# A change to a kernel

A Trainium2 kernel in raw Bass. Each change is traced through the code before it is run; then its result is given, and at the end why.

## The inputs

The reference program's inputs, by name, type and shape:

~~~text
L0_attn_x: float32 [16, 256, 128]
L0_attn_Wq: float32 [128, 128]
L0_attn_Wk: float32 [128, 128]
L0_attn_Wv: float32 [128, 128]
L0_attn_Wo: float32 [128, 128]
L0_attn_bo: float32 [128]
L0_ffn_weight_q: int8 [128, 128]
L0_ffn_weight_scale: float32 [128]
L0_ffn_bias: float32 [128]
L1_attn_Wq: float32 [128, 128]
L1_attn_bq: float32 [128]
L1_attn_Wk: float32 [128, 128]
L1_attn_bk: float32 [128]
L1_attn_Wv: float32 [128, 128]
L1_attn_bv: float32 [128]
L1_attn_W0: float32 [128, 128]
L1_attn_b0: float32 [128]
L1_ffn_W1: float32 [512, 128]
L1_ffn_b1: float32 [512]
L1_ffn_W2: float32 [128, 512]
L1_ffn_b2: float32 [128]
L2_attn_Wq: float32 [128, 128]
L2_attn_bq: float32 [128]
L2_attn_Wk: float32 [128, 128]
L2_attn_bk: float32 [128]
L2_attn_Wv: float32 [128, 128]
L2_attn_bv: float32 [128]
L2_attn_Wo: float32 [128, 128]
L2_attn_bo: float32 [128]
L2_ffn_Wg: float32 [128, 32]
L2_ffn_W1: float32 [32, 128, 64]
L2_ffn_W2: float32 [32, 64, 128]
L2_ffn_W3: float32 [32, 128, 64]
L2_ffn_Ws1: float32 [128, 128]
L2_ffn_Ws2: float32 [128, 128]
L2_ffn_Ws3: float32 [128, 128]
L3_attn_Wq: float32 [128, 1024]
L3_attn_bq: float32 [1024]
L3_attn_Wk: float32 [128, 1024]
L3_attn_bk: float32 [1024]
L3_attn_Wv: float32 [128, 1024]
L3_attn_bv: float32 [1024]
L3_attn_Wo: float32 [1024, 128]
L3_attn_bo: float32 [128]
L3_attn_gamma: float32 [64]
L3_attn_beta: float32 [64]
L3_ffn_norm_g: float32 [128]
L3_ffn_norm_b: float32 [128]
L3_ffn_slot_g: float32 [128]
L3_ffn_slot_b: float32 [128]
L3_ffn_scale: float32 [1]
L3_ffn_slot_embeds: float32 [16, 64, 128]
L3_ffn_Wg: float32 [16, 128, 256]
L3_ffn_bg: float32 [16, 256]
L3_ffn_Wu: float32 [16, 128, 256]
L3_ffn_bu: float32 [16, 256]
L3_ffn_Wd: float32 [16, 256, 128]
L3_ffn_bd: float32 [16, 128]
~~~

## The kernel

This version passes the check below. Parts that the changes do not touch are left out, as marked.

~~~python
from contextlib import ExitStack
import numpy as np
import concourse.bass as bass
from concourse import mybir
F32 = mybir.dt.float32
F32R = mybir.dt.float32r
BF16 = mybir.dt.bfloat16
I8 = mybir.dt.int8
U32 = mybir.dt.uint32
ALU = mybir.AluOpType
ACT = mybir.ActivationFunctionType
AX = mybir.AxisListType
P = 128
D = 128
B, N = 16, 256
T = B * N
NT = T // P
TB = N // P
CH = 512
# ... lines 20 to 25 stand in the diff
    for d in (HD8, D):
        inv = (np.float32(1.0) / np.power(np.float32(10000.0), np.arange(0, d, 2, dtype=np.float32) / np.float32(d)))
        ang = pos * inv.astype(np.float32)[None, :]
        for f in (np.cos, np.sin):
            t = np.repeat(f(ang).astype(np.float32), 2, axis=1)
            out.append(np.tile(t, (1, D // d)).T)
    return out
def const_columns():
    p = np.arange(P)
    c = {"ident": np.eye(P)}
# ... lines 36 to 42 stand in the diff
    c["future0"] = np.where(k[None, :] > p[:, None], -25.0, 0.0)
    c["future1"] = np.where(p[None, :] > p[:, None], -25.0, 0.0)
    own = np.zeros((P, TB, 8))
    for t in range(TB):
        own[p, t, (t * P + p) // 32] = 1.0
    c["own1"] = (1.0 + own).reshape(P, TB * 8)
    c["block"] = (p[:, None] // 32) == np.arange(4)[None, :]
    c["expert"] = np.tile(np.arange(32), (P, 1))
    sel = np.zeros((P, 16, P))
    for pair in range(16):
        for m in range(P):
# ... lines 54 to 74 stand in the diff
        where[k] = (at, v.shape[1])
        at += v.shape[1]
    return where, at
class Signal:
    def __init__(self, nc, name):
        self.sem, self.base, self.end = nc.alloc_semaphore(name), 0, 0
# ... lines 81 to 85 left out
    def all(self):
        return self.sem, self.end
class Own:
    def __init__(self, nc, eng, name):
        self.eng, self.sem, self.n = eng, nc.alloc_semaphore(name), 0
# ... lines 91 to 94 left out
class Core:
    def __init__(self, nc):
        self.nc, self.signals = nc, {}
        self.ps = nc.alloc_psum_tensor("psum", [P, 8, BANK], F32)
        self.banks = [self.ps[:, i, :] for i in range(8)]
        self.dve_own = Own(nc, nc.vector, "dve_own")
        self.act_own = Own(nc, nc.scalar, "act_own")
        self.pool_own = Own(nc, nc.gpsimd, "pool_own")
    def steps(self, name, n):
        if name not in self.signals:
            self.signals[name] = Signal(self.nc, name)
        return self.signals[name].begin(n)
    def meet(self, *signals):
        for eng in (self.nc.tensor, self.nc.scalar, self.nc.vector, self.nc.gpsimd, self.nc.sync):
            for s in signals:
                eng.wait_ge(*s.all())
    def load(self, name, *pairs, eng=None):
        sem = self.nc.alloc_semaphore(f"{name}_landed")
        for dst, src in pairs:
            (eng or self.nc.sync).dma_start(dst, src).then_inc(sem, 16)
        return sem, 16 * len(pairs)
# ... lines 116 to 121 left out
def spread(v, n):
    return v.unsqueeze(2).to_broadcast((v.shape[0], v.shape[1], n))
def norm_tiles(c, name, src, dst, n, dstT=None, affine=None, groups=4, biases=(), landed=None, bias_landed=None):
    nc = c.nc
    pe, act, dve, pool = nc.tensor, nc.scalar, nc.vector, nc.gpsimd
    with ExitStack() as ctx:
        sb = lambda k, s: ctx.enter_context(nc.sbuf_tensor(f"{name}_{k}", s, F32))
# ... lines 129 to 133 left out
        banks = c.banks
# ... lines 135 to 139 left out
        def dve_program():
            for i in range(groups + 1):
                if i < groups:
                    w = slice(i * g, i * g + g)
                    if landed:
                        dve.wait_ge(*landed[i])
# ... lines 146 to 157 left out
                if i >= 1:
                    for k in range((i - 1) * g, i * g):
                        if dst is None and k >= slots:
                            dve.wait_ge(*turned((k - slots) // 4))
                        dve.tensor_scalar(ring[:, k % slots, :], src[:, k, :], mv[:, k, 0:1], rs[:, k:k + 1],
                                          ALU.subtract, ALU.mult).then_inc(normed.sem, 1)
        def act_program():
            nc.scalar.preload_act_table_set("natural_log_exp_and_others")
            def root(i):
# ... lines 167 to 169 left out
                act.activation(rs[:, w], rs[:, w], ACT.Exp, scale=-0.5).then_inc(rooted.sem, 1)
            for i in range(groups + 1):
                if i < groups:
                    root(i)
                if i >= 1 and turns:
                    for q in range((i - 1) * g // 4, i * g // 4):
                        act.wait_ge(*turned(q))
                        act.copy(dstT[:, q * CH:(q + 1) * CH], banks[q % 4][:, :]).then_inc(moved.sem, 1)
# ... lines 178 to 201 left out
        dve_program()
        act_program()
        pool_program()
        pe_program()
# ... lines 206 to 232 stand in the diff
        for n, k in enumerate("qkvo"):
            pe.transpose(c.banks[4][:, n * D:(n + 1) * D], w0[k], c.ident)
        for n, k in enumerate("qk"):
            pe.matmul(c.banks[5][:, n * D:(n + 1) * D], w0[k], c.turn, start=True, stop=True)
# ... lines 237 to 253 stand in the diff
        act.copy(t.tmp[:, :, :], pair(c.banks[5], 2 * D)).then_inc(kept.sem, 1)
# ... lines 255 to 301 stand in the diff
        def project_v(b):
            pe.wait_ge(*turned_q(2 * b))
            for t in range(TB):
# ... lines 305 to 351 stand in the diff
                pe.wait_ge(*exped(2 * (p - 2) + 1))
            for t in range(TB):
                for e in range(2):
                    h = 2 * j + e
                    rows = slice(ROW * (h % 4), ROW * (h % 4) + ROW)
                    mm = pe.matmul(S(p, e)[:, t * N:(t + 1) * N], q[b % 2][rows, h // 4, t * P:(t + 1) * P],
                                   ks[b % 2][rows, h // 4, :], start=(t == 0 or not causal), stop=not causal,
                                   skip_group_check=causal)
            if causal:
                for e in range(2):
                    pe.matmul(S(p, e)[:, 0:N], c.mask400, c.future0, start=False, stop=True, skip_group_check=True)
                    mm = pe.matmul(S(p, e)[:, N + P:2 * N], c.mask400, c.future1, start=False, stop=True,
                                   skip_group_check=True)
            mm.then_inc(scored.sem, 1)
        def turn(p, e):
# ... lines 367 to 369 left out
            for kt in range(TB):
                for t in range(TB):
                    mm = pe.transpose(PT(e)[:, kt * N + t * P:kt * N + (t + 1) * P],
                                      Pr[:, p % 3, e, t, kt * P:(kt + 1) * P], c.ident)
            mm.then_inc(turned.sem, 1)
        def weigh(p):
            b, j = divmod(p, PB)
            if j == 0:
# ... lines 378 to 390 stand in the diff
                beside.pe_step(j)
            background(0, j)
        for p in range(NP + 6):
            b, j = divmod(p, PB)
            if 2 <= p < NP + 2:
# ... lines 396 to 403 left out
            if 2 <= p < NP + 2:
                weigh(p - 2)
    def dve_program():
        def rope_turn(b, j):
            k = "qk"[j]
# ... lines 409 to 434 stand in the diff
            if e == 0:
                dve.wait_ge(*scored(p))
            if p >= 4:
                dve.wait_ge(*exped(2 * (p - 4) + e))
# ... lines 439 to 445 left out
        def move_odd(p):
            dve.wait_ge(*turned(2 * p + 1))
            if p >= 2:
                dve.wait_ge(*weighed(p - 2))
            dve.tensor_copy(PTs[p % 2][:, 1, :, :], PT(1).rearrange("p (k n) -> p k n", k=TB)).then_inc(odd.sem, 1)
        def add(b):
            dve.wait_ge(*through(b))
# ... lines 453 to 465 stand in the diff
        for j in range(steps):
            if beside:
                beside.dve_step(j)
            background(0, j)
        for p in range(NP + 6):
# ... lines 471 to 475 left out
            if p < NP:
                maxima(p, 0)
                maxima(p, 1)
            if b + 1 < B:
                background(b + 1, j)
# ... lines 481 to 492 stand in the diff
                act.wait_ge(*turned(2 * (p - 3) + e))
            if p >= 4 and e == 0:
                act.wait_ge(*inverted(p - 4))
            for t in range(TB):
                ins = act.activation(Pr[:, p % 3, e, t, :], S(p, e)[:, t * N:(t + 1) * N], ACT.Exp,
                                     bias=nm[:, p % 4, e, t:t + 1], accum_out=rsum[:, p % 4, e, t:t + 1])
            ins.then_inc(exped.sem, 1)
        def move_even(p):
            act.wait_ge(*turned(2 * p))
# ... lines 502 to 531 stand in the diff
            if b or j:
                pool.wait_ge(*parted(2 * b + j - 1))
            pool.tensor_tensor(rot[:, :], t1[:, :], t2[:, :], ALU.add).then_inc(rotated.sem, 1)
# ... lines 535 to 542 stand in the diff
                if p:
                    if e == 0:
# ... lines 545 to 556 stand in the diff
class Int8:
    G, ROUND = 4, 12582912.0
    NG = NT // 4
    steps = NG + 2
    def __init__(self, c, sb, x, xn, wq8, wscale):
        self.c, self.x, self.xn, self.wq8, self.wscale = c, x, xn, wq8, wscale
        G, NG = self.G, self.NG
        self.wf, self.wT = sb("wf", [P, D]), sb("wT", [P, D], BF16)
        self.amax, self.xs, self.xi, self.shift = sb("amax", [P, NT]), sb("xscale", [P, NT]), sb("xinv", [P, NT]), sb("shift", [P, 1])
        self.xq = [sb(f"xq{i}", [P, G, D]) for i in range(2)]
        self.xqT = [sb(f"xqT{i}", [P, G, P], BF16) for i in range(2)]
        self.ys = [sb(f"y{i}", [P, G, D]) for i in range(2)]
        self.w_cast, self.w_turned, self.w_kept = (c.steps(f"int8_{k}", 1) for k in ("cast", "wT", "kept"))
        self.rounded, self.turned, self.moved = (c.steps(f"int8_{k}", NG) for k in ("rounded", "turned", "moved"))
        self.made, self.scaled, self.added = (c.steps(f"int8_{k}", NG) for k in ("made", "scaled", "added"))
        self.ends = (self.made, self.added)
    def dve_step(self, g):
        c, dve, G = self.c, self.c.nc.vector, self.G
        if g == 0:
# ... lines 576 to 582 left out
            dve.tensor_copy(self.wT[:, :], c.banks[3][:, 0:P]).then_inc(self.w_kept.sem, 1)
# ... lines 584 to 593 left out
    def pe_step(self, g):
        c, pe, G = self.c, self.c.nc.tensor, self.G
# ... lines 596 to 606 left out
        if 2 <= g < self.steps:
# ... lines 608 to 611 left out
            else:
                pe.wait_ge(*self.w_kept(0))
# ... lines 614 to 616 left out
            mm.then_inc(self.made.sem, 1)
    def act_step(self, g):
        c, act, G = self.c, self.c.nc.scalar, self.G
        if 1 <= g <= self.NG:
            j = g - 1
            act.wait_ge(*self.turned(j))
            if j >= 2:
                act.wait_ge(*self.made(j - 2))
            act.activation(self.xqT[j % 2][:, :, :], c.banks[j % 2][:, :].rearrange("p (t q) -> p t q", t=G), ACT.Identity,
                           bias=self.shift[:, 0:1]).then_inc(self.moved.sem, 1)
        if 2 <= g < self.steps:
            j = g - 2
            act.wait_ge(*self.made(j))
            if j >= 2:
                act.wait_ge(*self.added(j - 2))
            for t in range(G):
                k = j * G + t
                ins = act.activation(self.ys[j % 2][:, t, :], c.banks[2 + j % 2][:, t * P:(t + 1) * P], ACT.Identity,
                                     scale=self.xs[:, k:k + 1])
            ins.then_inc(self.scaled.sem, 1)
    def pool_step(self, g):
        pool, G = self.c.nc.gpsimd, self.G
        if 2 <= g < self.steps:
# ... lines 640 to 643 left out
            pool.tensor_tensor(xk, xk, y, ALU.add).then_inc(self.added.sem, 1)
def ffn_ternary(c, name, x, xnT, w1, b1, w2):
# ... lines 646 to 648 left out
    FT = F // P
    NG = NCH * FT
    ROUND = 12582912.0
    with ExitStack() as ctx:
        sb = lambda k, s, dt=F32: ctx.enter_context(nc.sbuf_tensor(f"{name}_{k}", s, dt))
        tern = sb("tern", [P, F])
        w1T, w2T = sb("w1T", [P, FT, P]), sb("w2T", [P, FT, P])
        part, tot, inv = sb("part", [P, 1]), sb("tot", [P, 1]), sb("inv", [P, 1])
        h = [sb(f"h{i}", [P, FT, CH]) for i in range(2)]
        summed, spread_ = c.steps("summed", 2), c.steps("spread", 2)
        rounded, turned, kept = c.steps("rounded", 2), c.steps("turned", 2), c.steps("kept", 2)
        made, gelued = c.steps("made", NG), c.steps("gelued", NG)
        out, added = c.steps("out", NCH), c.steps("added", NCH)
        def dve_program():
            for i, (wsrc, wdst) in enumerate(((w1.rearrange("p t d -> p (t d)"), w1T), (w2, w2T))):
                dve.tensor_reduce(part[:, :], wsrc, AX.X, ALU.add, apply_absolute_value=True).then_inc(summed.sem, 1)
# ... lines 665 to 673 left out
                dve.tensor_copy(wdst[:, :, :], c.banks[6][:, :].rearrange("p (t d) -> p t d", t=FT)).then_inc(kept.sem, 1)
            for ch in range(NCH):
                dve.wait_ge(*out(ch))
                xs = x[:, ch * 4:(ch + 1) * 4, :]
                dve.tensor_tensor(xs, xs, c.banks[4 + ch % 2].rearrange("p (t d) -> p t d", d=D),
                                  ALU.add).then_inc(added.sem, 1)
        def pe_program():
            for i in range(2):
                pe.wait_ge(*summed(i))
                pe.matmul(c.banks[7][:, 0:1], c.ones, part[:, :], start=True, stop=True).then_inc(spread_.sem, 1)
# ... lines 684 to 687 left out
            pe.wait_ge(*kept.all())
# ... lines 689 to 716 left out
def chunk_attention(c, name, x, xnT, w, bcol, bv, own1, block):
# ... lines 718 to 722 left out
    scale = float(np.float32(1.0) / np.sqrt(np.float32(D)))
    with ExitStack() as ctx:
        sb = lambda k, s, dt=F32: ctx.enter_context(nc.sbuf_tensor(f"{name}_{k}", s, dt))
        q, k = [sb(f"q{i}", [P, CH]) for i in range(2)], [sb(f"k{i}", [P, CH]) for i in range(2)]
        V = [sb(f"v{i}", [P, CH // P, D]) for i in range(4)]
# ... lines 728 to 732 left out
        S, TR, X, Y, M = c.banks[0:2], c.banks[2], c.banks[3], c.banks[4], dict(zip("qkv", c.banks[5:8]))
        projected, qk_moved, v_moved = c.steps("projected", 3 * NCH), c.steps("qk", 2 * NCH), c.steps("v", NCH)
        scored, centred, exped = c.steps("scored", B), c.steps("centred", B), c.steps("exped", B)
        zed, scaled, summed, wide = (c.steps(f"{n}", B) for n in ("zed", "scaled", "summed", "wide"))
        turned, moved, mixed, comb = (c.steps(f"{n}", B) for n in ("turned", "moved", "mixed", "combined"))
        through, added = c.steps("through", B), c.steps("added", B)
# ... lines 739 to 886 left out
        sb = lambda k, s, dt=F32: ctx.enter_context(nc.sbuf_tensor(f"{name}_{k}", s, dt))
# ... lines 888 to 891 left out
        half = NT // 2
# ... lines 893 to 965 left out
def experts(c, name, x, xnT, weightT, w1, w3, w2, ws, sel):
# ... lines 967 to 970 left out
    NI = NCH * R
    with ExitStack() as ctx:
        sb = lambda k, s, dt=F32: ctx.enter_context(nc.sbuf_tensor(f"{name}_{k}", s, dt))
# ... lines 974 to 982 left out
        G, U, Wb, Y = c.banks[0:2], c.banks[2:4], c.banks[4:6], c.banks[6:8]
# ... lines 984 to 986 left out
        zeroed, w_high, w_low = c.steps("zeroed", 2), c.steps("w_high", len(groups)), c.steps("w_low", len(groups))
        split = c.steps("split", 1)
        next_cast, next_parted = c.steps("next_cast", 2 * NCH - 2), c.steps("next_parted", 2 * NCH - 2)
        made, silu, hid = (c.steps(f"{k}", NI) for k in ("made", "silu", "hid"))
        down, added = c.steps("down", NI), c.steps("added", NCH)
        down_cast, down_parted = c.steps("down_cast", 2), c.steps("down_parted", 2)
        rounded, parted = c.steps("rounded", NI), c.steps("parted", NI)
# ... lines 994 to 1129 left out
FK = F3 // P
HB = B // 2
EP = E3 // 2
def slot_dispatch(c, half, xl, xlT, seT, affine, slots, Ex, Dn, nm, z, zi):
# ... lines 1134 to 1137 left out
    L, TR, X = c.banks[0:3], c.banks[3:5], c.banks[5:7]
# ... lines 1139 to 1142 left out
    mixed, kept = c.steps("mixed", n), c.steps("gathered", n)
# ... lines 1144 to 1229 left out
    made, gelued, hid = (c.steps(f"{k}", E3 * FK) for k in ("made", "gelued", "hid"))
# ... lines 1231 to 1293 left out
    mixed, added = c.steps("mixed", n), c.steps("added", n)
# ... lines 1295 to 1369 left out
        sb = lambda k, s, dt=F32: ctx.enter_context(nc.sbuf_tensor(f"{name}_{k}", s, dt))
# ... lines 1371 to 1380 left out
        for half in range(2):
# ... lines 1382 to 1384 left out
def final_norms(c, x, xl, xnT, xlT, se, seT, bgu, bgT, buT, cols, sc, bias, landed):
    nc = c.nc
    pe, act, dve, pool = nc.tensor, nc.scalar, nc.vector, nc.gpsimd
    NG, g = 4, NT // 4
    EPS = 1e-5
    nk = E3 * FK
    GN, BN, GS, BS = (cols[:, k:k + 1] for k in range(4))
    with ExitStack() as ctx:
        sb = lambda k, s: ctx.enter_context(nc.sbuf_tensor(f"norms_{k}", s, F32))
# ... lines 1394 to 1532 left out
HP = H3 // 2
# ... lines 1534 to 1538 left out
    def __init__(self, c, sb, a, brow, gamma, beta):
        self.c, self.raw, self.brow, self.gamma, self.beta = c, None, brow, gamma, beta
        self.hi = {k: sb(f"whi_{k}", [P, INNER], F32R) for k in "qk"}
        self.lo = {k: sb(f"wlo_{k}", [P, INNER], F32R) for k in "qk"}
        self.mean = sb("w_mean", [P, 4, H3])
        self.g8, self.b8 = sb("gamma8", [P, 1]), sb("beta8", [P, 1])
        self.dram = [a[f"L3_attn_W{k}"] for k in "qkv"]
        self.wo_dram = a["L3_attn_Wo"].rearrange("(q p) o -> p q o", p=P)
        self.landed = [c.nc.alloc_semaphore(f"raw_{k}_landed") for k in "qk"]
        self.averaged, self.parted = c.steps("w_averaged", 4), c.steps("w_parted", 3)
    def load(self):
        sync = self.c.nc.sync
        sync.dma_start(self.raw, self.dram[0]).then_inc(self.landed[0], 16)
        sync.wait_ge(*self.parted(0))
        sync.dma_start(self.raw, self.dram[1]).then_inc(self.landed[1], 16)
# ... lines 1554 to 1573 left out
def iterated_attention(c, name, x, xnT, weights, brow, gamma, beta, store):
    nc = c.nc
    pe, act, dve, pool = nc.tensor, nc.scalar, nc.vector, nc.gpsimd
    O, M = c.banks[6][:, 0:N], c.banks[7]
    S = lambda p, e: c.banks[2 * (p % 2) + e]
    PT = lambda e: c.banks[4 + e]
    qslot = lambda u, s: (4 * u + s) % 3
    NPS = NU * ROUNDS
    pair = lambda u, s, hp: (u * STEPS + s) * GP + hp
    place = lambda p: (p // ROUNDS, p // GP % STEPS, p % GP)
    half = lambda e: slice(e * HD3, (e + 1) * HD3)
    with ExitStack() as ctx:
        sb = lambda k, s, dt=F32: ctx.enter_context(nc.sbuf_tensor(f"{name}_{k}", s, dt))
# ... lines 1587 to 1592 left out
        V = [sb(f"v{i}", [P, TB, GW]) for i in range(2)]
# ... lines 1594 to 1597 left out
        Pr = [sb(f"p{i}", [P, 2, TB, N]) for i in range(3)]
        PTs = [sb(f"pt{i}", [P, 2, TB, N]) for i in range(2)]
        nm, rsum, rinv = (sb(k, [P, 4, 2, TB]) for k in ("nm", "rsum", "rinv"))
        g8, b8, wo = weights.g8, weights.b8, sb("wo", [P, HP, 2, D], F32R)
# ... lines 1602 to 1617 left out
        scored, weighed, inverted = (c.steps(k, NPS) for k in ("scored", "weighed", "inverted"))
# ... lines 1619 to 1764 left out
        def act_program():
# ... lines 1766 to 1771 left out
            def lay(u, n):
                t = n % 2
                act.wait_ge(*turned_p(4 * u + n))
                if n >= 2 and u >= 2:
                    act.wait_ge(*diff_squared(2 * (u - 2)))
                elif n < 2:
                    act.wait_ge(*summed(4 * u + 2 + t))
                dst = qf(u, 0)[:, :, t * P:(t + 1) * P] if n >= 2 else kt_[t]
                gb = (gamma, beta) if n >= 2 else (g8[:, 0:1], b8[:, 0:1])
                src = M.rearrange("p (j n) -> p j n", n=P)
                act.activation(dst, src, ACT.Identity, bias=gb[1], scale=gb[0]).then_inc(affine.sem, 1)
# ... lines 1783 to 1789 left out
            def exps(p, e):
# ... lines 1791 to 1795 left out
                for t in range(TB):
                    ins = act.activation(Pr[p % 3][:, e, t, :], S(p, e)[:, t * N:(t + 1) * N], ACT.Exp,
                                         bias=nm[:, p % 4, e, t:t + 1], accum_out=rsum[:, p % 4, e, t:t + 1])
# ... lines 1799 to 1853 left out
        def dve_program():
            own = c.dve_own
            def add_bias(u, n):
# ... lines 1857 to 1862 left out
                dst = V[u % 2][:, t, :] if n >= 4 else wks[n // 2][:, t, :]
# ... lines 1864 to 1876 left out
            def split_q(u, t):
# ... lines 1878 to 1881 left out
                n_ = slice(t * P, (t + 1) * P)
                hi, lo, f = qh[qslot(u, 0)][:, :, n_], ql[qslot(u, 0)][:, :, n_], qf(u, 0)[:, :, n_]
# ... lines 1884 to 1921 left out
            def step_end(u, s):
                b, g = divmod(u, 2)
                dst = yT[s][:, b * N:(b + 1) * N]
                dve.wait_ge(*y_made(STEPS * u + s))
                if g == 0:
                    dve.tensor_copy(dst, M[:, 0:N]).then_inc(y_kept.sem, 1)
                else:
                    dve.wait_ge(*y_kept(STEPS * (u - 1) + s))
                    dve.tensor_tensor(dst, dst, M[:, 0:N], ALU.add).then_inc(y_kept.sem, 1)
            def split_v():
                dve.wait_ge(*v_in)
                own(dve.tensor_copy(whi["v"][:, :], v_raw))
                dve.tensor_tensor(wlo["v"][:, :], v_raw, whi["v"][:, :].bitcast(F32), ALU.subtract).then_inc(wv_split.sem, 1)
            def split_wo():
# ... lines 1936 to 1938 left out
                dve.tensor_tensor(wo[:, :, 1, :], raw3, wo[:, :, 0, :].bitcast(F32), ALU.subtract).then_inc(wo_split.sem, 1)
# ... lines 1940 to 1966 left out
            dve.wait_ge(*diff_squared.all())
# ... lines 1968 to 1970 left out
            dve.wait_ge(*y_kept.all())
# ... lines 1972 to 1988 left out
        def pool_program():
# ... lines 1990 to 1997 left out
            def scale(u, n):
                pool.wait_ge(*refined(2 * u + n // 2))
                w3 = wks[n // 2][:, n % 2, :].rearrange("p (h d) -> p h d", d=HD3)
                pool.tensor_tensor(w3, w3, spread(rs[:, n % 2, :], HD3), ALU.mult).then_inc(scaled.sem, 1)
            def split_k(u, t):
# ... lines 2003 to 2005 left out
                n_ = slice(t * P, (t + 1) * P)
                hi, lo = kh[u % 2][:, :, n_], kl[u % 2][:, :, n_]
                c.pool_own(pool.tensor_copy(hi, kt_[t]))
                pool.tensor_tensor(lo, kt_[t], hi.bitcast(F32), ALU.subtract).then_inc(k_split.sem, 1)
            def differ(u, s):
                pool.wait_ge(*pair_low(pair(u, s, GP - 1)))
                pool.tensor_tensor(qf(u, s)[:, :, :], qf(u, s + 1)[:, :, :], qf(u, s)[:, :, :], ALU.subtract).then_inc(differed.sem, 1)
            def norm(p, e):
# ... lines 2014 to 2016 left out
                pool.tensor_tensor(P3, P3, spread(rinv[:, p % 4, e, :], N), ALU.mult).then_inc(normed.sem, 1)
            def split_x(b):
                if b:
                    pool.wait_ge(*produced(12 * b - 1))
                f, hi, lo = xnT[:, b * N:(b + 1) * N], xhi[:, :], xlo[:, :]
                c.pool_own(pool.tensor_copy(hi, f))
                pool.tensor_tensor(lo, f, hi.bitcast(F32), ALU.subtract).then_inc(x_split.sem, 1)
# ... lines 2024 to 2048 left out
        def sp_program():
            for g in range(4):
                nc.sync.wait_ge(*result(g))
                store(g)
# ... lines 2053 to 2057 left out
        c.meet(result)
def program(nc, a, const, out):
    c = Core(nc)
    pe, act, dve, pool = nc.tensor, nc.scalar, nc.vector, nc.gpsimd
    with ExitStack() as ctx:
# ... lines 2063 to 2070 stand in the diff
        table = eb("table", [P, width])
        tab = lambda k: table[:, where[k][0]:where[k][0] + where[k][1]]
        c.ident, c.turn, c.ones = kept[:, 0, :], tab("turn"), kept[:, 1, :]
        xd = a["L0_attn_x"].rearrange("b (t p) d -> p (b t) d", p=P)
        kept_in = c.load("kept", (kept[:, 0, :], c.const("ident")), (kept[:, 1, :], c.const("ones")))
        x_in = [c.load(f"x{i}", (x[:, i * 8:(i + 1) * 8, :], xd[:, i * 8:(i + 1) * 8, :])) for i in range(4)]
        wsq, pairs = {}, []
# ... lines 2078 to 2087 left out
        bq, bk, b1 = eb("bq1", [P, 1]), eb("bk1", [P, 1]), eb("b1", [P, 4])
        pairs += [(bq[:, :], col(a["L1_attn_bq"])), (bk[:, :], col(a["L1_attn_bk"]))]
        pairs += [(b1[:, f:f + 1], col(a["L1_ffn_b1"][f * P:(f + 1) * P])) for f in range(4)]
        w1, w2 = eb("w1", [P, 4, D]), eb("w2", [P, 4 * P])
# ... lines 2092 to 2110 left out
                  (w1e[:, :, :], a["L2_ffn_W1"].rearrange("e d h -> d e h")),
                  (w3e[:, :, :], a["L2_ffn_W3"].rearrange("e d h -> d e h")),
                  (w2e[:, :, :], a["L2_ffn_W2"].rearrange("(q e) h d -> (e h) q d", e=2))]
        pairs.append((table[:, late:width], const[:, late:width]))
# ... lines 2115 to 2121 stand in the diff
            xn = xb("xn", [P, NT, D])
            norm_tiles(c, "norm0", x, xn, NT, xnT, biases=(rows["L0_attn_bo"][:, :], rows["L0_ffn_bias"][:, :]),
                       landed=x_in, bias_landed=small_in)
            masks = c.steps("masks_made", 1)
            for eng in (pe, act, dve, pool):
                eng.wait_ge(*table_in)
                eng.wait_ge(*small_in)
# ... lines 2129 to 2142 stand in the diff
        ffn_ternary(c, "tern", x, xnT, w1[:, :, :], b1, w2[:, :])
        for eng in (pe, act, dve, pool):
            eng.wait_ge(*experts_in)
        norm_tiles(c, "norm2", x, None, NT, xnT, biases=(w2l["L2_attn_bo"][:, :],))
        chunk_attention(c, "chunks", x, xnT, {k: w2l[f"L2_attn_W{k}"][:, :] for k in "qkvo"},
                        {k: w2l[f"L2_attn_b{k}"][:, 0:1] for k in "qk"}, w2l["L2_attn_bv"][:, :],
                        tab("own1"), tab("block"))
        with nc.sbuf_tensor("weightT", [NE2, T], F32) as weightT:
# ... lines 2151 to 2195 left out
        iterated_attention(c, "attn3", x, xnT, weights, {k: v[:, :] for k, v in b3.items()}, gam[:, 0:1], bet[:, 0:1], store)
        nc.sync.wait_ge(stored, 64)
def kernel(**inputs):
    import concourse.bacc as bacc
    from concourse.bass_utils import run_bass_kernel_spmd
# ... lines 2201 to 2207 stand in the diff
    program(nc, aps, aps["const"], out)
    r = run_bass_kernel_spmd(nc, [{f"in_{k}": v for k, v in arrays.items()}], core_ids=[0])
    return r.results[0]["out"]
~~~

## The check

Each version is built for the chip and then run in the instruction-level simulator with its race detector on. The run must end, and the outputs must be finite and agree with the reference within bounds. A version can fail by a data race, a semaphore race, a deadlock, NaN or inf, wrong values, a read of memory that it has not written, or a refusal by the build. The simulator fills memory that was never written with NaN and refuses most reads of bytes that still belong to an earlier tile.

## Change 1, to the kernel above

~~~diff
--- before.py
+++ after.py
@@ -20,6 +20,7 @@
 NCH = T // CH
 H8, HD8 = 16, 8
 BANK = 512
+QK_SCALE = (np.float32(1.0 / HD8), np.float32(1.0) / np.sqrt(np.float32(HD8)))
 def rope_tables():
     pos = np.arange(N, dtype=np.float32)[:, None]
     out = []
@@ -36,7 +37,14 @@
     turn = np.zeros((P, P))
     turn[p ^ 1, p] = np.where(p % 2 == 0, -1.0, 1.0)
     c["turn"] = turn
-    c["cos0"], c["sin0"], c["cos1"], c["sin1"] = rope_tables()
+    for layer, (cos, sin) in enumerate((rope_tables()[0:2], rope_tables()[2:4])):
+        c[f"cosk{layer}"], c[f"sink{layer}"] = cos, sin
+        c[f"cosq{layer}"], c[f"sinq{layer}"] = cos * QK_SCALE[layer], sin * QK_SCALE[layer]
+    f = np.arange(P)
+    head, d = f // HD8, f % HD8
+    perm = np.zeros((P, P))
+    perm[f, 32 * (head % 4) + HD8 * (head // 4) + d] = 1.0
+    c["perm"] = perm
     c["ones"] = np.ones((P, P))
     c["before"] = p[:, None] < p[None, :]
     k = np.arange(N)
@@ -54,21 +62,6 @@
             sel[2 * pair + m // 64::32, pair, m][0:2] = 1.0
     c["sel"] = sel.reshape(P, 16 * P)
     return {k: np.ascontiguousarray(v, dtype=np.float32) for k, v in c.items()}
-def stack_columns():
-    r = np.arange(P)
-    j, part, d = r // 32, r // HD8 % 4, r % HD8
-    stack = np.zeros((P, 4, 4, P))
-    kinds = (part < 2, part >= 2, part % 2 == 0, part % 2 == 1)
-    for n, on in enumerate(kinds):
-        for g in range(4):
-            stack[(32 * g + HD8 * j + d)[on], n, g, r[on]] = 1.0
-    dup = np.zeros((P, 4, P))
-    for g in range(4):
-        on = r % 32 < HD8
-        dup[(32 * g + HD8 * (r // 32) + r % 32)[on], g, r[on]] = 1.0
-    return {"stack": stack.reshape(P, -1).astype(np.float32), "dup": dup.reshape(P, -1).astype(np.float32)}
-def all_columns():
-    return const_columns() | stack_columns()
 def const_layout(columns):
     at, where = 0, {}
     for k, v in columns.items():
@@ -206,27 +199,24 @@
         c.meet(rooted, normed, scaled, turned, moved, biased)
 GQ8, ROW8 = 4, 32
 class Tiles8:
-    def __init__(self, sb):
+    def __init__(self, nc, sb):
+        self.spilled = [nc.dram_tensor(f"a8_spilled{i}", [ROW8, 2, GQ8, N], F32, kind="Internal") for i in range(2)]
         self.q, self.k = ([sb(f"a8_{k}{i}", [P, GQ8, N], F32R) for i in range(2)] for k in "qk")
         self.vz = [sb(f"a8_v{i}", [P, TB, H8 * ROW8]) for i in range(2)]
-        self.part_hi, self.part_lo = sb("a8_part_hi", [P, N], F32R), sb("a8_part_lo", [P, N], F32R)
-        self.stack = sb("a8_stack", [P, 4, GQ8, P], F32R)
+        self.part_hi, self.part_lo = ([sb(f"a8_part_{k}{i}", [P, N], F32R) for i in range(2)] for k in ("hi", "lo"))
+        self.spread = [sb(f"a8_spread{i}", [P, GQ8, N]) for i in range(2)]
         self.t1, self.t2, self.rot = (sb(f"a8_{k}", [P, N]) for k in ("t1", "t2", "rot"))
         self.Pr = sb("a8_p", [P, 3, 2, TB, N])
         self.PTs = [sb(f"a8_pt{i}", [P, 2, TB, N]) for i in range(2)]
         self.nm, self.rsum, self.rinv = (sb(f"a8_{k}", [P, 4, 2, TB]) for k in ("nm", "rsum", "rinv"))
-        self.oT = [sb(f"a8_oT{i}", [P, GQ8, N]) for i in range(2)]
+        self.oT = [sb(f"a8_oT{i}", [P, N]) for i in range(2)]
         self.w0, self.wr0, self.wr1 = sb("a8_w0", [P, 4, D]), sb("a8_wr0", [P, 2, D]), sb("a8_wr1", [P, 2, D])
         self.tmp, self.br1 = sb("a8_tmp", [P, 2, D]), sb("a8_br1", [P, 2])
-        self.wo = [sb(f"a8_wo{i}", [P, GQ8, D]) for i in range(2)]
-def prepare8(c, t, w0, w1, bias1):
+        self.wo = [sb(f"a8_wo{i}", [P, D]) for i in range(2)]
+def prepare8(c, t, w0, w1, bias1, perm):
     nc = c.nc
     pe, act, pool = nc.tensor, nc.scalar, nc.gpsimd
-    flat = t.Pr[:, :, :, :, :].rearrange("p i e t n -> p (i e t n)")
-    n_stack = 4 * GQ8 * P
-    stack_raw, dup_raw = flat[:, 0:n_stack], flat[:, n_stack:n_stack + GQ8 * P]
-    raw_in = c.load("stack", (stack_raw, c.const("stack")), (dup_raw, c.const("dup")))
-    made, kept, stack_cast, zeroed = c.steps("w_made", 2), c.steps("w_kept", 2), c.steps("stack_cast", 1), c.steps("v_zeroed", 2)
+    made, kept, zeroed = c.steps("w_made", 2), c.steps("w_kept", 2), c.steps("v_zeroed", 2)
     pair = lambda bank, at: bank[:, at:at + 2 * D].rearrange("p (k d) -> p k d", d=D)
     four = lambda bank: bank.rearrange("p (k d) -> p k d", d=D)
     def pe_program():
@@ -237,17 +227,12 @@
             mm = pe.transpose(c.banks[5][:, (2 + n) * D:(3 + n) * D], w1[k], c.ident)
         mm.then_inc(made.sem, 1)
         pe.wait_ge(*kept(0))
-        pe.wait_ge(*raw_in)
         for n, k in enumerate("qk"):
             pe.matmul(c.banks[6][:, n * D:(n + 1) * D], t.tmp[:, n, :], c.turn, start=True, stop=True)
             pe.matmul(c.banks[6][:, 2 * D + n:2 * D + n + 1], c.turn, bias1[k], start=True, stop=True)
-        for g in range(GQ8):
-            pe.matmul(c.banks[4][:, g * D:(g + 1) * D], dup_raw[:, g * P:(g + 1) * P], t.w0[:, 3, :], start=True, stop=True)
-            mm = pe.matmul(c.banks[5][:, g * D:(g + 1) * D], dup_raw[:, g * P:(g + 1) * P], w1["o"], start=True, stop=True)
-        mm.then_inc(made.sem, 1)
+        pe.matmul(c.banks[7][:, 0:D], perm, t.w0[:, 3, :], start=True, stop=True)
+        pe.matmul(c.banks[7][:, D:2 * D], perm, w1["o"], start=True, stop=True).then_inc(made.sem, 1)
     def act_program():
-        act.wait_ge(*raw_in)
-        act.copy(t.stack[:, :, :, :].rearrange("p a g m -> p (a g m)"), stack_raw).then_inc(stack_cast.sem, 1)
         act.wait_ge(*made(0))
         act.copy(t.w0[:, :, :], four(c.banks[4]))
         act.copy(t.wr0[:, :, :], pair(c.banks[5], 0))
@@ -255,47 +240,49 @@
         act.wait_ge(*made(1))
         act.copy(t.wr1[:, :, :], pair(c.banks[6], 0))
         act.copy(t.br1[:, :], c.banks[6][:, 2 * D:2 * D + 2])
-        act.copy(t.wo[0][:, :, :], four(c.banks[4]))
-        act.copy(t.wo[1][:, :, :], four(c.banks[5])).then_inc(kept.sem, 1)
+        for i in range(2):
+            ins = act.copy(t.wo[i][:, :], c.banks[7][:, i * D:(i + 1) * D])
+        ins.then_inc(kept.sem, 1)
     def pool_program():
         for v in t.vz:
             pool.memset(v[:, :, :], 0.0).then_inc(zeroed.sem, 1)
     pe_program()
     act_program()
     pool_program()
-    return kept.all(), stack_cast.all(), zeroed.all()
-def attention8(c, x, xnT, tiles, ready, w, wo4, rope, scale, bias, causal, beside=None):
+    return kept.all(), zeroed.all()
+def attention8(c, x, xnT, tiles, ready, w, wo, rope, bias, causal, beside=None):
     nc = c.nc
     pe, act, dve, pool, sp = nc.tensor, nc.scalar, nc.vector, nc.gpsimd, nc.sync
-    cos, sin = rope
     O, M = c.banks[6][:, 0:N], c.banks[7]
     S = lambda p, e: c.banks[2 * (p % 2) + e]
     PT = lambda e: c.banks[4 + e]
     GQ, ROW = GQ8, ROW8
     PB = H8 // 2
-    NP, NG = B * PB, B * GQ
-    q, ks, vz, part_hi, part_lo, stack = tiles.q, tiles.k, tiles.vz, tiles.part_hi, tiles.part_lo, tiles.stack
+    NP = B * PB
+    q, ks, vz, part_hi, part_lo, spreads = tiles.q, tiles.k, tiles.vz, tiles.part_hi, tiles.part_lo, tiles.spread
     t1, t2, rot, Pr, PTs, oT = tiles.t1, tiles.t2, tiles.rot, tiles.Pr, tiles.PTs, tiles.oT
     nm, rsum, rinv = tiles.nm, tiles.rsum, tiles.rinv
     bias_of = {k: (0.0 if bias is None else bias[k]) for k in ("q", "qr", "k", "kr")}
     steps = PB if beside is None else max(PB, beside.steps)
     projected, turned_q = c.steps("projected", 3 * B), c.steps("rope_turned", 2 * B)
     rotated, parted = c.steps("rope_added", 2 * B), c.steps("hi_lo_parted", 2 * B)
-    stacked, laid = c.steps("qk_stacked", 4 * B), c.steps("qk_laid", 4 * B)
+    away, landed, laid = c.steps("parts_away", 32 * 2 * B), c.steps("parts_landed", 32 * 2 * B), c.steps("qk_laid", 2 * B)
     v_ready = c.steps("v_parted", TB * B)
     scored, inverted, weighed = (c.steps(k, NP) for k in ("scored", "inverted", "weighed"))
     maxed, exped, normed, turned = (c.steps(k, 2 * NP) for k in ("maxed", "exped", "normed", "turned"))
     even, odd = c.steps("even_moved", NP), c.steps("odd_moved", NP)
-    out_moved, through, added = c.steps("out_moved", NG), c.steps("through_wo", B), c.steps("added", B)
+    out_moved, through, added = c.steps("out_moved", B), c.steps("through_wo", B), c.steps("added", B)
     def pe_program():
         for signal in ready:
             pe.wait_ge(*signal)
         def project(b, j):
             k = "qk"[j]
             if j:
-                pe.wait_ge(*laid(4 * b + 1))
+                pe.wait_ge(*v_ready(TB * b + TB - 1))
+            elif b >= 3:
+                pe.wait_ge(*added(b - 3))
             elif b:
-                pe.wait_ge(*laid(4 * b - 1))
+                pe.wait_ge(*turned_q(2 * b - 1))
             pe.matmul(M[:, 0:N], w[k], xnT[:, b * N:(b + 1) * N], start=True, stop=True)
             pe.matmul(M[:, N:2 * N], w[k + "r"], xnT[:, b * N:(b + 1) * N],
                       start=True, stop=True).then_inc(projected.sem, 1)
@@ -305,47 +292,26 @@
                 mm = pe.matmul(M[:, t * P:(t + 1) * P], xnT[:, b * N + t * P:b * N + (t + 1) * P],
                                w["v"], start=True, stop=True)
             mm.then_inc(projected.sem, 1)
-        def stack_up(b, j, half):
-            if half:
-                pe.wait_ge(*laid(4 * b + 2 * j))
-            elif j and b >= 2:
-                pe.wait_ge(*added(b - 2))
-            elif j == 0:
-                pe.wait_ge(*v_ready(TB * b + TB - 1))
-            pe.wait_ge(*parted(2 * b + j))
-            for g in (2 * half, 2 * half + 1):
-                for n_, pt in enumerate((part_hi, part_lo)):
-                    mm = pe.matmul(M[:, (g % 2) * N:(g % 2 + 1) * N], stack[:, 2 * j + n_, g, :], pt[:, :],
-                                   start=(n_ == 0), stop=(n_ == 1))
-            mm.then_inc(stacked.sem, 1)
         def through_wo(b):
             if b + 2 < B:
                 pe.wait_ge(*turned_q(2 * (b + 2) + 1))
-            elif b + 1 < B:
-                pe.wait_ge(*laid(4 * B - 1))
             else:
                 pe.wait_ge(*added(b - 1))
-            pe.wait_ge(*out_moved(GQ * b + GQ - 1))
+            pe.wait_ge(*out_moved(b))
             for t in range(TB):
-                for g in range(GQ):
-                    mm = pe.matmul(M[:, t * P:(t + 1) * P], oT[b % 2][:, g, t * P:(t + 1) * P], wo4[:, g, :],
-                                   start=(g == 0), stop=(g == GQ - 1))
+                mm = pe.matmul(M[:, t * P:(t + 1) * P], oT[b % 2][:, t * P:(t + 1) * P], wo, start=True, stop=True)
             mm.then_inc(through.sem, 1)
         def background(b, j):
             if j == 0:
                 project(b, 0)
             elif j == 1:
                 project_v(b)
-            elif j in (2, 3):
-                stack_up(b, 0, j - 2)
-            elif j == 4:
+            elif j == 2:
                 project(b, 1)
-            elif j in (6, 7):
-                stack_up(b, 1, j - 6)
         def scores(p):
             b, j = divmod(p, PB)
             if j == 0:
-                pe.wait_ge(*laid(4 * b + 3))
+                pe.wait_ge(*laid(2 * b + 1))
             if p == 0 and beside:
                 pe.wait_ge(*beside.scaled.all())
             if p >= 2:
@@ -378,13 +344,14 @@
                 pe.wait_ge(*v_ready(TB * b + TB - 1))
             pe.wait_ge(*even(p))
             pe.wait_ge(*odd(p))
-            if p >= 2 and p % 2 == 0:
-                pe.wait_ge(*out_moved(p // 2 - 1))
+            if j == 0 and b:
+                pe.wait_ge(*out_moved(b - 1))
             for kt in range(TB):
                 for e in range(2):
                     h = 2 * j + e
                     mm = pe.matmul(O[ROW * (h % 4):ROW * (h % 4) + ROW, :], vz[b % 2][:, kt, h * ROW:(h + 1) * ROW],
-                                   PTs[p % 2][:, e, kt, :], start=(kt == 0), stop=(kt == TB - 1))
+                                   PTs[p % 2][:, e, kt, :], start=(h < 4 and kt == 0), stop=(h >= H8 - 4 and kt == TB - 1),
+                                   skip_group_check=True)
             mm.then_inc(weighed.sem, 1)
         for j in range(steps):
             if beside:
@@ -409,26 +376,27 @@
             dve.wait_ge(*projected(3 * b + 2 * j))
             if b or j:
                 dve.wait_ge(*rotated(2 * b + j - 1))
+            cos, sin = rope[k]
             dve.scalar_tensor_tensor(out=t1[:, :], in0=M[:, 0:N], scalar=bias_of[k], in1=cos,
                                      op0=ALU.add, op1=ALU.mult)
             dve.scalar_tensor_tensor(out=t2[:, :], in0=M[:, N:2 * N], scalar=bias_of[k + "r"], in1=sin,
                                      op0=ALU.add, op1=ALU.mult).then_inc(turned_q.sem, 1)
         def hi_lo(b, j):
             dve.wait_ge(*rotated(2 * b + j))
-            if b or j:
-                dve.wait_ge(*stacked(4 * b + 2 * j - 1))
-            if j == 0:
-                c.dve_own(dve.tensor_scalar(rot[:, :], rot[:, :], scale, None, ALU.mult))
-            c.dve_own(dve.tensor_copy(part_hi[:, :], rot[:, :]))
-            dve.tensor_tensor(part_lo[:, :], rot[:, :], part_hi[:, :].bitcast(F32), ALU.subtract).then_inc(parted.sem, 1)
+            if b:
+                dve.wait_ge(*landed(32 * (2 * b + j - 1) - 1))
+            hi, lo = part_hi[j], part_lo[j]
+            c.dve_own(dve.tensor_copy(hi[:, :], rot[:, :]))
+            dve.tensor_tensor(lo[:, :], rot[:, :], hi[:, :].bitcast(F32), ALU.subtract).then_inc(parted.sem, 1)
         def lay_v(b, t):
             dve.wait_ge(*projected(3 * b + 1))
             if b >= 2:
                 dve.wait_ge(*weighed((b - 1) * PB - 1))
-            out = vz[b % 2][:, t, :].rearrange("p (h c) -> p h c", c=ROW)[:, :, 0:HD8]
-            src = M[:, t * P:(t + 1) * P].rearrange("p (h d) -> p h d", d=HD8)
+            width = H8 * ROW
+            out = bass.AP(tensor=vz[b % 2], offset=t * width, ap=[[TB * width, P], [4 * ROW + HD8, 4], [ROW, 4], [1, HD8]])
+            src = M[:, t * P:(t + 1) * P].rearrange("p (i r d) -> p i r d", r=4, d=HD8)
             if bias is not None:
-                dve.tensor_tensor(out, src, bias["v"].rearrange("p (h d) -> p h d", d=HD8), ALU.add).then_inc(v_ready.sem, 1)
+                dve.tensor_tensor(out, src, bias["v"].rearrange("p (i r d) -> p i r d", r=4, d=HD8), ALU.add).then_inc(v_ready.sem, 1)
             else:
                 dve.tensor_copy(out, src).then_inc(v_ready.sem, 1)
         def maxima(p, e):
@@ -453,13 +421,13 @@
             xs = x[:, b * TB:(b + 1) * TB, :]
             dve.tensor_tensor(xs, xs, M[:, 0:N].rearrange("p (t d) -> p t d", d=D), ALU.add).then_inc(added.sem, 1)
         def background(b, j):
-            if j in (0, 4):
-                rope_turn(b, j // 4)
+            if j in (0, 2):
+                rope_turn(b, j // 2)
             elif j == 1:
                 hi_lo(b, 0)
                 lay_v(b, 0)
                 lay_v(b, 1)
-            elif j == 5:
+            elif j == 3:
                 hi_lo(b, 1)
         for signal in ready:
             dve.wait_ge(*signal)
@@ -481,12 +449,11 @@
             if j == 5 and b:
                 add(b - 1)
     def act_program():
-        def lay(b, j, half):
-            act.wait_ge(*stacked(4 * b + 2 * j + half))
+        def lay(b, j):
+            act.wait_ge(*landed(32 * (2 * b + j + 1) - 1))
             if b >= 2:
                 act.wait_ge(*scored((b - 1) * PB - 1))
-            act.copy((q, ks)[j][b % 2][:, 2 * half:2 * half + 2, :],
-                     M.rearrange("p (g n) -> p g n", g=2)).then_inc(laid.sem, 1)
+            act.copy((q, ks)[j][b % 2][:, :, :], spreads[j][:, :, :]).then_inc(laid.sem, 1)
         def exps(p, e):
             act.wait_ge(*maxed(2 * p + e))
             if p >= 3:
@@ -502,30 +469,27 @@
             if p >= 2:
                 act.wait_ge(*weighed(p - 2))
             act.copy(PTs[p % 2][:, 0, :, :], PT(0).rearrange("p (k n) -> p k n", k=TB)).then_inc(even.sem, 1)
-        def copy_out(G):
-            b, g = divmod(G, GQ)
-            act.wait_ge(*weighed(2 * G + 1))
-            if g == 0 and b >= 2:
+        def copy_out(b):
+            act.wait_ge(*weighed(b * PB + PB - 1))
+            if b >= 2:
                 act.wait_ge(*through(b - 2))
-            act.copy(oT[b % 2][:, g, :], O).then_inc(out_moved.sem, 1)
+            act.copy(oT[b % 2][:, :], O).then_inc(out_moved.sem, 1)
         for j in range(steps):
             if beside:
                 beside.act_step(j)
-            if j in (2, 3, 6, 7):
-                lay(0, j // 4, j % 2)
-        for p in range(NP + 2):
+        for j in range(2):
+            lay(0, j)
+        for p in range(NP + 3):
             b, j = divmod(p, PB)
-            if 2 <= p:
+            if b and j == 2:
+                copy_out(b - 1)
+            if 2 <= p < NP + 2:
                 move_even(p - 2)
-            if b + 1 < B and j in (2, 3):
-                lay(b + 1, 0, j - 2)
-            elif b + 1 < B and j in (6, 7):
-                lay(b + 1, 1, j - 6)
+            if b + 1 < B and j in (4, 6):
+                lay(b + 1, j // 2 - 2)
             if p < NP:
                 exps(p, 0)
                 exps(p, 1)
-            if p >= 3 and p % 2:
-                copy_out((p - 3) // 2)
     def pool_program():
         def rotate(b, j):
             pool.wait_ge(*turned_q(2 * b + j))
@@ -535,8 +499,8 @@
         for j in range(steps):
             if beside:
                 beside.pool_step(j)
-            if j in (0, 4):
-                rotate(0, j // 4)
+            if j in (0, 2):
+                rotate(0, j // 2)
         for p in range(NP + 1):
             b, j = divmod(p, PB)
             for e in range(2):
@@ -545,12 +509,33 @@
                         pool.wait_ge(*inverted(p - 1))
                     P3 = Pr[:, (p - 1) % 3, e, :, :]
                     pool.tensor_tensor(P3, P3, spread(rinv[:, (p - 1) % 4, e, :], N), ALU.mult).then_inc(normed.sem, 1)
-            if b + 1 < B and j in (0, 4):
-                rotate(b + 1, j // 4)
+            if b + 1 < B and j in (0, 2):
+                rotate(b + 1, j // 2)
+    def sp_program():
+        wide = GQ * N
+        for b in range(B):
+            for j in range(2):
+                box = tiles.spilled[j]
+                sp.wait_ge(*parted(2 * b + j))
+                for n, half in enumerate((part_hi[j], part_lo[j])):
+                    dst = bass.AP(tensor=box, offset=n * wide, ap=[[N, GQ], [2 * wide, ROW], [1, N]])
+                    sp.dma_start(dst, half[:, :].bitcast(F32)).then_inc(away.sem, 16)
+                sp.wait_ge(*away(32 * (2 * b + j + 1) - 1))
+                if b:
+                    sp.wait_ge(*laid(2 * (b - 1) + j))
+                for n in range(2):
+                    if j == 0:
+                        src = bass.AP(tensor=box, offset=n * wide, ap=[[2 * wide, ROW], [0, 2], [1, wide]])
+                        dst = bass.AP(tensor=spreads[j], offset=n * wide, ap=[[2 * wide, 2 * ROW], [1, wide]])
+                    else:
+                        src = bass.AP(tensor=box, offset=0, ap=[[wide, 2 * ROW], [1, wide]])
+                        dst = bass.AP(tensor=spreads[j], offset=n * wide, ap=[[2 * wide, 2 * ROW], [1, wide]])
+                    sp.dma_start(dst, src).then_inc(landed.sem, 16)
     pe_program()
     dve_program()
     act_program()
     pool_program()
+    sp_program()
     c.meet(added, laid, normed, weighed, out_moved)
     if beside:
         c.meet(*beside.ends)
@@ -2063,8 +2048,7 @@
         sb = lambda k, s, dt=F32: ctx.enter_context(nc.sbuf_tensor(f"sb_{k}", s, dt))
         x, xnT = sb("x", [P, NT, D]), sb("xnT", [P, T])
         where, width = const_layout(const_columns())
-        all_where, _ = const_layout(all_columns())
-        c.const = lambda k: const[:, all_where[k][0]:all_where[k][0] + all_where[k][1]]
+        c.const = lambda k: const[:, where[k][0]:where[k][0] + where[k][1]]
         kept = sb("kept", [P, 2, P])
         early = ExitStack()
         eb = lambda k, s, dt=F32: early.enter_context(nc.sbuf_tensor(f"sb_{k}", s, dt))
@@ -2115,7 +2099,7 @@
         for eng in (pe, act, dve, pool):
             eng.wait_ge(*kept_in)
         eights = ExitStack()
-        t8 = Tiles8(lambda k, s, dt=F32: eights.enter_context(nc.sbuf_tensor(f"sb_{k}", s, dt)))
+        t8 = Tiles8(nc, lambda k, s, dt=F32: eights.enter_context(nc.sbuf_tensor(f"sb_{k}", s, dt)))
         w1s = {k: wsq[f"L1_attn_W{k}"][:, :] for k in "qkv"} | {"o": wsq["L1_attn_W0"][:, :]}
         with ExitStack() as first:
             xb = lambda k, s, dt=F32: first.enter_context(nc.sbuf_tensor(f"int8_{k}", s, dt))
@@ -2129,14 +2113,16 @@
             dve.tensor_scalar(mask400[:, :], c.ident, 400.0, None, ALU.mult)
             dve.tensor_copy(future0[:, :], tab("future0"))
             dve.tensor_copy(future1[:, :], tab("future1")).then_inc(masks.sem, 1)
-            ready = prepare8(c, t8, {k: wsq[f"L0_attn_W{k}"][:, :] for k in "qkvo"}, w1s, {"q": bq[:, 0:1], "k": bk[:, 0:1]})
+            ready = prepare8(c, t8, {k: wsq[f"L0_attn_W{k}"][:, :] for k in "qkvo"}, w1s,
+                             {"q": bq[:, 0:1], "k": bk[:, 0:1]}, tab("perm"))
             experts_in = c.load("experts", *pairs)
             int8 = Int8(c, xb, x, xn, wq8[:, :].bitcast(I8), rows["L0_ffn_weight_scale"][:, :])
             w = {k: t8.w0[:, n, :] for n, k in enumerate("qkv")} | {k + "r": t8.wr0[:, n, :] for n, k in enumerate("qk")}
-            attention8(c, x, xnT, t8, (*ready, masks.all()), w, t8.wo[0], (tab("cos0"), tab("sin0")), 1.0 / HD8, None, True, int8)
+            attention8(c, x, xnT, t8, (*ready, masks.all()), w, t8.wo[0][:, :], {k: (tab(f"cos{k}0"), tab(f"sin{k}0")) for k in "qk"},
+                       None, True, int8)
         norm_tiles(c, "norm1", x, None, NT, xnT, biases=(rows["L1_attn_b0"][:, :], rows["L1_ffn_b2"][:, :]))
         w = {k: w1s[k] for k in "qkv"} | {k + "r": t8.wr1[:, n, :] for n, k in enumerate("qk")}
-        attention8(c, x, xnT, t8, (), w, t8.wo[1], (tab("cos1"), tab("sin1")), float(np.float32(1.0) / np.sqrt(np.float32(HD8))),
+        attention8(c, x, xnT, t8, (), w, t8.wo[1][:, :], {k: (tab(f"cos{k}1"), tab(f"sin{k}1")) for k in "qk"},
                    {"q": bq[:, 0:1], "k": bk[:, 0:1], "v": rows["L1_attn_bv"][:, :], "qr": t8.br1[:, 0:1], "kr": t8.br1[:, 1:2]},
                    False)
         eights.close()
@@ -2201,7 +2187,7 @@
     nc = bacc.Bacc("TRN2", target_bir_lowering=False, num_devices=1)
     arrays = {k: np.ascontiguousarray(v) for k, v in inputs.items()}
     arrays["L0_ffn_weight_q"] = arrays["L0_ffn_weight_q"].view(np.int32)
-    arrays["const"] = np.concatenate(list(all_columns().values()), axis=1)
+    arrays["const"] = np.concatenate(list(const_columns().values()), axis=1)
     aps = {k: nc.dram_tensor(f"in_{k}", v.shape, mybir.dt.from_np(v.dtype), kind="ExternalInput").ap()
            for k, v in arrays.items()}
     out = nc.dram_tensor("out", (B, N, D), F32, kind="ExternalOutput").ap()
~~~

### Trace

**1. The hunks in diff order.**
- Constants: `cosq/sinq` and `cosk/sink` per layer, `perm` added, `stack` and `dup` gone.
- `Tiles8`: two DRAM boxes `a8_spilled{i}`, two `part_hi/lo`, two `spread`, one-plane `oT` and `wo`; `stack` gone.
- `prepare8`: `perm` matmuls into bank 7, two copies to `wo`.
- `attention8` PE: `stack_up` removed; new waits around M (bank 7); O (bank 6) accumulates over a batch.
- DVE: `hi_lo` waits on `landed`; `lay_v` gets a skewed output.
- ACT: `lay` copies `spreads` to `q`/`ks`; one `copy_out` per batch.
- Pool: `rotate` moves to j = 0, 2. SP: new program with `away` and `landed`.
- Callers: new arguments, constants and table columns.

**2. Constants and `prepare8`.** Head h, element d is f = 8h+d, and `perm[f, 32*(h%4)+8*(h//4)+d]`. The matmul gives row m = the permuted row of the transposed Wo, [128,128]; `w0` is behind `kept(0)`, and `pe` waits `table_in`. Which table columns fall after `late` is on a line left out. M's first later write waits `ready`, which holds `kept.all()`. Scaling cos and sin for q scales the whole rotated q, bias included, so dropping the `scale` multiply closes. Space: table +4.5 KiB, parts +2, `spread` +8, against `stack` -8, `oT` -6, `wo` -3; it shrinks while `Tiles8` is live.

**3. Is `lay_v` plus O right?** The output offset is 136i+32r+d for h = 4i+r, that is 32h+8i+d. The largest end is 408+96+8 = 512, the row of one t. Dim 0 steps TB*512, one whole row. Head h therefore writes PSUM partitions 32(h%4) upward, with nonzero columns only at 8(h//4)+d. The others come from the memset in `prepare8`, and each pass writes the same places. `start=(h < 4 and kt == 0)` gives one clear per quadrant at j = 0 or 1. The Trainium skill's PSUM page makes the clear per bank and quadrant, so h = 4..15 add and heads in other quadrants are untouched. Closed.

**4. Does O get overwritten early?** `weigh(8b)` waits `out_moved(b - 1)`. ACT issues `copy_out(b-1)` at p = 8b+2, after `weighed(8b-1)`, and before `move_even(8b)`. No cycle arises: PE's weigh of 8b-1 falls at p = 8b+1. The last copy is p = 130, b = 16, j = 2, inside `range(NP + 3)`. `oT` reuse waits `through(b-2)`.

**5. M order.** In batch b PE writes q, v, k of b+1, then Wo of b-1 (its exact place in the loop is left out, but it waits `turned_q(2(b+1)+1)`). v waits `turned_q(2b)`, k waits the second `v_ready`, and q of b >= 3 waits `added(b-3)`. For b = 1, 2 no Wo result intervenes and `turned_q(2b-1)` covers k. The tail, b = 14 and 15, waits `added(b-1)`. Closed.

**6. The DMA layouts.** `away`: source partition 32g+r goes to box[r, n, g, :], since `[[N, GQ], [2 * wide, ROW], [1, N]]` walks g, then r. wide = 1024 and a box row is 2048 elements. For q, the 64 entries are r repeated twice and land on partitions 4r+2c+n: hi, lo, hi, lo. For k, the 64 entries are (r, half), landing on 4r+2half+n: hi, hi, lo, lo. The product sums all four hi/lo pairs, and r = 8(h%4)+d gives rows 32(h%4)..+31. The SBUF destinations step partitions in dim 0 only, which is the form the Trainium skill's DMA page allows. The element counts agree: 64*1024 on each side. Values closed.

**7. Buffer reuse.** Let s = 2b+j. For b >= 1 `hi_lo` waits 32(s-1), meant as steps 0..s-2 landed, so `part_hi[j]` and the box have been read. The spreads' overwrite waits `laid(s-2)`. SP waits `away` = 32(s+1) before reading the box, and issues no further `away` DMA until then, so that count is unambiguous. A second call begins after `meet` on `laid`, whose last value follows all landings.

**8. Is `landed` unambiguous in the same way?** First trip: step 0 issues two DMAs, +16 each. SP then waits `parted(1)`, sends two `away` DMAs, waits `away` = 64, has no `laid` wait since b = 0, and issues step 1's two DMAs on the same `landed`. Nothing SP passes requires step 0's 32 to have arrived:
- `parted(1)` comes from `hi_lo(0, 1)`, where `if b:` skips the landed wait.
- For b >= 1, step s waits only through step s-2, by `landed(32 * (2 * b + j - 1) - 1)` and by `laid(2 * (b - 1) + j)`.

Middle trip, b = 5, j = 1, s = 11: DVE waits 32*10, steps 0..9, and `laid(9)` also follows step 9. Step 10's two DMAs may still run when step 11's are issued. ACT's wait for step 10 is 32*11 = 352, reached equally by 16 from one step-10 DMA and 16 mixed from the rest and step 11. The last pair, s = 30 and 31, is the same.

**9. Could another edge order step s-1 before step s?** ACT `lay(b+1, 0)` at j = 4 waits step 2(b+1), but DVE's `hi_lo(b+1, 1)` is at j = 3, and its inputs (`rotated`, `turned_q`, `projected`, `v_ready`) do not pass through that `lay`. In the prologue both ACT `lay`s follow the whole loop while DVE and Pool proceed without them. From step 1 to 2, `hi_lo(1, 0)` waits only 32, which is step 0.

Could the `away` completion between them serve? The Trainium skill's DMA page says a semaphore write follows earlier writes of its own SDMA engine. `away` has slowest dims 4 and 128, so k = 4; the spread DMAs have 32 or 64 against 64, so k = 16. Four engines finishing says nothing for the other twelve. The same page says completion is not FIFO per issuing engine, and warns that two in-flight DMAs sharing a semaphore let the later one's early increments fill the count.

**10. Consequence.** ACT's `lay` can start on `spreads[0]` before both q DMAs have landed, and DVE's reuse wait is equally ambiguous. The delay of step 1's rotation, spill and DRAM round trip makes it unlikely in time, but no wait orders it. A checker that treats one queue's increments as ordered would accept it.

**11. Weighing.** Layouts, M, O and the waits for progress close: SP step s needs `laid(s-2)`, which ACT gives earlier. The remaining fault is on `landed`: increments of step s are not ordered after the wait for step s-1, from s = 1 on. That is first a semaphore race; a data race on `spread` would only be its consequence. The forecast is a semaphore race on `parts_landed`, with some doubt over how strictly same-queue DMA increments are treated.

Verdict before the run: it fails with a semaphore race (chance of passing: 24 in 100).

### Result

The version failed with a semaphore race.

~~~text
SemaphoreRace: Activation (I-6147) waits for semaphore $136 parts_landed >= 32, which can be met by SP (I-8323) (incremented it to 16), SP (I-8324) (incremented it to 32) and also by SP (I-8329) (incremented it to 48), SP (I-8330) (incremented it to 64): on hardware the wait may pass after either.
~~~

## Trying a fix

Step 8 found this: the Activation wait for 32 is `lay(0, 0)`, SP I-8323 and I-8324 are step 0's spread DMAs, I-8329 and I-8330 step 1's. SP must see step s-1's full `landed` count before issuing step s, as `away` already does, without another semaphore.

~~~diff
--- before.py
+++ after.py
@@ -522,4 +522,6 @@
                     sp.dma_start(dst, half[:, :].bitcast(F32)).then_inc(away.sem, 16)
                 sp.wait_ge(*away(32 * (2 * b + j + 1) - 1))
+                if b or j:
+                    sp.wait_ge(*landed(32 * (2 * b + j) - 1))
                 if b:
                     sp.wait_ge(*laid(2 * (b - 1) + j))
~~~

Every increment of step s now follows all 32 of each earlier step, so the counts read by `lay`, `hi_lo` and SP are unambiguous. The added wait needs only DMAs already issued, so it adds no cycle; semaphore count and space stay the same. The second call is separated by `meet` on `laid`. What remains is a fault this early report hid, in the skewed `lay_v`, the batch-long O accumulation or left-out waits. Chance of passing: 82 in 100.

The patched version passed the check.

The run confirms that the added wait removes the race and that no second fault showed; it was not run on a chip. The patch cures the fault, giving up the overlap of a batch's q spread with its k spread. "SP must see step s-1's full `landed` count" rests on the try's own choice of no further semaphore: one semaphore each for q and k would also do. For even s from 2 on that count was already in, so the added wait matters for odd s only. No other printed place needs mending.

## Why change 1 failed

The rule is the message's: a wait for a count must not be reachable by increments that are ordered neither after it nor after those it counts. Before the change no DMA lay on this path. Stacking went through PE and ACT, whose waits ordered each step.

The DMA page's warning about a shared semaphore applies: a chip could let ACT copy an incomplete `spreads[0]`. That is possible rather than certain, because the second pair starts only after a DRAM round trip.

The trace in hindsight. The forecast was right. Step 8 decided it for the first trip, and step 9 ruled out the `away` completion as a substitute edge, by the engine counts 4 and 16. Steps 8 to 11 go too far for even s. DVE reaches `hi_lo(b, 0)` at p = 8(b-1)+1, after `maxima` at p = 8(b-1) has waited `scored(p)`, and PE issues those scores only after `laid(2 * b + 1)` of the batch before, so step 2b is issued after step 2b-1 has landed. Step 8's "waits only through step s-2" and step 9's passage from step 1 to 2 miss this edge, step 11's "from s = 1 on" holds for odd s only, and step 10 is wrong that DVE's reuse wait is equally ambiguous, since the same edge has already met that count. Step 10's doubt, that a checker might treat one queue's increments as ordered, is settled by the message: it does not here. The patched version's pass supports the layouts, M and O orders closed in steps 3 to 6, in the simulator only. Step 2's table columns and step 5's place of the Wo pass rested on left-out lines. Step 7's single `away` count was sound, and the patched version keeps it.

To carry over. When DMAs that different waits count share one completion semaphore, check that each later DMA is issued after the earlier wait has passed, or after the increments that this wait counts have arrived, first trip included. DMAs that one wait counts together may be in flight together. A guard such as `if b:` or a wait two steps back can leave two steps in flight.
